# Start-up input loads moved from the ScalarE queue to the SP queue, and the first layer's query-weight rounding pulled ahead of the key/query product loop

A Trainium2 kernel in raw Bass, reviewed for correctness before it was run.

## The reference

~~~python
import numpy as np
import jax
import jax.numpy as jnp
def _softmax(x, axis=-1):
    return jax.nn.softmax(x, axis=axis)
def _gelu(x):
    return jax.nn.gelu(x, approximate=True)
def _silu(x):
    return jax.nn.silu(x)
def _sigmoid(x):
    return jax.nn.sigmoid(x)
def _layernorm(x, axis=-1, eps=1e-05):
    m = jnp.mean(x, axis=axis, keepdims=True)
    v = jnp.var(x, axis=axis, keepdims=True)
    return (x - m) / jnp.sqrt(v + eps)
def _scatter_add(tgt, idx, src, axis=0):
    return tgt.at[idx].add(src)
def _segment_sum(src, seg, n):
    return jax.ops.segment_sum(src, seg, n)
kernel_name = 'mk_xattn_ffn_d2_seqx_r8_1f17cd'
def setup_inputs(seed: int=0):
    np.random.seed(seed)
    _w = jnp.asarray
    def _rec_inputs():
        import jax
        import jax.numpy as jnp
        _rk = jax.random.key(seed)
        x = -7.109e-05 + 0.9999 * jax.random.normal(jax.random.fold_in(_rk, 1), (8, 128, 512), jnp.float32)
        _lenS = 128 - jax.random.randint(jax.random.fold_in(_rk, 7), (8,), 0, max(1, 128 // 4) + 1, jnp.int32)
        _lenS2 = 128 - jax.random.randint(jax.random.fold_in(_rk, 8), (8,), 0, max(1, 128 // 4) + 1, jnp.int32)
        _ctx_4096P = jax.random.normal(jax.random.fold_in(_rk, 11), (8, 16, 512), jnp.float32)
        _ctx_4096c = jax.random.dirichlet(jax.random.fold_in(_rk, 511), 0.3 * jnp.ones((16,), jnp.float32), (8, 128))
        _ctx_4096t = jnp.einsum('bsk,bkd->bsd', _ctx_4096c, _ctx_4096P)
        _ctx_4096t = _ctx_4096t * jax.lax.rsqrt(jnp.mean(jnp.square(_ctx_4096t)) + 1e-12) * 0.953939
        ctx_4096 = -2.6191e-05 + 0.999952 * (_ctx_4096t + 0.3 * jax.random.normal(jax.random.fold_in(_rk, 611), (8, 128, 512), jnp.float32))
        _validS = jnp.arange(128)[None, :] < _lenS[:, None]
        _validS2 = jnp.arange(128)[None, :] < _lenS2[:, None]
        _causal = jnp.tril(jnp.ones((128, 128), dtype=bool))
        mask_1x1xSxS2_ff0 = jnp.where(jnp.ones((1, 1, 128, 128), dtype=bool), 0.0, -1000000000.0).astype(jnp.float32)
        return (x, ctx_4096, mask_1x1xSxS2_ff0)
    x, ctx_4096, mask_1x1xSxS2_ff0 = _rec_inputs()
    def _L0_xattn_setup():
        import jax, jax.numpy as jnp
        import numpy as np
        TEXT_DIM = 512
        FEATURE_DIM = 512
        def _xavier_uniform(key, shape):
            fan_in, fan_out = (shape[1], shape[0])
            limit = float(np.sqrt(6.0 / (fan_in + fan_out)))
            return jax.random.uniform(key, shape, jnp.float32, -limit, limit)
        key = jax.random.key(seed)
        k1, k2, k3, k4 = jax.random.split(key, 4)
        text = jax.random.normal(k1, (8, 256, TEXT_DIM), jnp.float32)
        features = jax.random.normal(k2, (8, 72, FEATURE_DIM), jnp.float32)
        Wq = _xavier_uniform(k3, (FEATURE_DIM, TEXT_DIM))
        bq = jnp.zeros((FEATURE_DIM,), jnp.float32)
        Wk = _xavier_uniform(k4, (FEATURE_DIM, FEATURE_DIM))
        bk = jnp.zeros((FEATURE_DIM,), jnp.float32)
        return {'text': text, 'features': features, 'Wq': Wq, 'bq': bq, 'Wk': Wk, 'bk': bk}
    _L0_xattn_all = _L0_xattn_setup()
    _L0_xattn_in = {k: v for k, v in _L0_xattn_all.items() if k in ('Wq', 'bq', 'Wk', 'bk')}
    del _L0_xattn_all
    def _L0_ffn_setup():
        import jax, jax.numpy as jnp
        import numpy as np
        RANKS = (8, 16, 32, 64)
        TOPK = 1
        SCALING = 1.0 / 4
        key = jax.random.key(seed)
        ks = jax.random.split(key, 7)
        D_IN, D_OUT, MAX_R, N_RANKS = (512, 512, 64, len(RANKS))
        B_, S_ = (4, 256)
        return {'hidden_states': jax.random.normal(ks[0], (B_, S_, D_IN), jnp.float32), 'W': jax.random.normal(ks[1], (D_OUT, D_IN), jnp.float32) * 0.02, 'b': jax.random.normal(ks[2], (D_OUT,), jnp.float32) * 0.02, 'A': jax.random.normal(ks[3], (MAX_R, D_IN), jnp.float32) * 0.02, 'B': jnp.zeros((D_OUT, MAX_R), jnp.float32) + jax.random.normal(ks[4], (D_OUT, MAX_R), jnp.float32) * 0.02, 'gate_w': jax.random.normal(ks[5], (N_RANKS, D_IN), jnp.float32) * 0.02, 'gate_b': jax.random.normal(ks[6], (N_RANKS,), jnp.float32) * 0.02}
    _L0_ffn_all = _L0_ffn_setup()
    _L0_ffn_in = {k: v for k, v in _L0_ffn_all.items() if k in ('W', 'b', 'A', 'B', 'gate_w', 'gate_b')}
    del _L0_ffn_all
    def _L1_xattn_setup():
        import jax, jax.numpy as jnp
        import numpy as np
        NUM_HEADS = 32
        NUM_KV_HEADS = 8
        HEAD_DIM = 128
        HIDDEN = 512
        EPS = 1e-05
        def rmsnorm(x, w, eps=EPS):
            xf = x.astype(jnp.float32)
            var = jnp.mean(xf * xf, axis=-1, keepdims=True)
            return w * (xf * jax.lax.rsqrt(var + eps)).astype(x.dtype)
        key = jax.random.key(seed)
        ks = jax.random.split(key, 10)
        B, Q, KV = (1, 128, 6404)
        s = 1.0 / np.sqrt(HIDDEN)
        return {'hidden_states': jax.random.normal(ks[0], (B, Q, HIDDEN), jnp.float32), 'cross_attention_states': jax.random.normal(ks[1], (B, KV, HIDDEN), jnp.float32), 'attention_mask': jnp.zeros((B, 1, Q, KV), jnp.float32), 'q_proj_w': jax.random.normal(ks[2], (NUM_HEADS * HEAD_DIM, HIDDEN), jnp.float32) * s, 'k_proj_w': jax.random.normal(ks[3], (NUM_KV_HEADS * HEAD_DIM, HIDDEN), jnp.float32) * s, 'v_proj_w': jax.random.normal(ks[4], (NUM_KV_HEADS * HEAD_DIM, HIDDEN), jnp.float32) * s, 'o_proj_w': jax.random.normal(ks[5], (HIDDEN, NUM_HEADS * HEAD_DIM), jnp.float32) * s, 'q_norm_w': jnp.ones((HEAD_DIM,), jnp.float32), 'k_norm_w': jnp.ones((HEAD_DIM,), jnp.float32)}
    _L1_xattn_all = _L1_xattn_setup()
    _L1_xattn_in = {k: v for k, v in _L1_xattn_all.items() if k in ('q_proj_w', 'k_proj_w', 'v_proj_w', 'o_proj_w', 'q_norm_w', 'k_norm_w')}
    del _L1_xattn_all
    def _L1_ffn_setup():
        import jax, jax.numpy as jnp
        import numpy as np
        GROUP_SIZE = 128
        def dequantize(imatrix, scales, zeros, group_size, out_dtype):
            rs = jnp.repeat(scales, group_size, axis=0)
            rz = jnp.repeat(zeros, group_size, axis=0)
            return ((imatrix.astype(rs.dtype) - rz.astype(rs.dtype)) * rs).astype(out_dtype)
        key = jax.random.key(seed)
        ks = jax.random.split(key, 10)
        H, I, G = (512, 1792, GROUP_SIZE)
        B, S = (4, 256)
        x = jax.random.normal(ks[0], (B, S, H), dtype=jnp.float32)
        gate_w = jax.random.randint(ks[1], (H, I), 0, 16, dtype=jnp.int32)
        gate_z = jax.random.randint(ks[2], (H // G, I), 0, 16, dtype=jnp.int32)
        gate_s = jax.random.uniform(ks[3], (H // G, I), dtype=jnp.float32) * 0.01
        up_w = jax.random.randint(ks[4], (H, I), 0, 16, dtype=jnp.int32)
        up_z = jax.random.randint(ks[5], (H // G, I), 0, 16, dtype=jnp.int32)
        up_s = jax.random.uniform(ks[6], (H // G, I), dtype=jnp.float32) * 0.01
        down_w = jax.random.randint(ks[7], (I, H), 0, 16, dtype=jnp.int32)
        down_z = jax.random.randint(ks[8], (I // G, H), 0, 16, dtype=jnp.int32)
        down_s = jax.random.uniform(ks[9], (I // G, H), dtype=jnp.float32) * 0.01
        return {'x': x, 'gate_w': gate_w, 'gate_z': gate_z, 'gate_s': gate_s, 'up_w': up_w, 'up_z': up_z, 'up_s': up_s, 'down_w': down_w, 'down_z': down_z, 'down_s': down_s}
    _L1_ffn_all = _L1_ffn_setup()
    _L1_ffn_in = {k: v for k, v in _L1_ffn_all.items() if k in ('gate_w', 'gate_z', 'gate_s', 'up_w', 'up_z', 'up_s', 'down_w', 'down_z', 'down_s')}
    del _L1_ffn_all
    return {'x': x, 'ctx_4096': ctx_4096, 'mask_1x1xSxS2_ff0': mask_1x1xSxS2_ff0, 'L0_xattn_Wq': _L0_xattn_in['Wq'], 'L0_xattn_bq': _L0_xattn_in['bq'], 'L0_xattn_Wk': _L0_xattn_in['Wk'], 'L0_xattn_bk': _L0_xattn_in['bk'], 'L0_ffn_W': _L0_ffn_in['W'], 'L0_ffn_b': _L0_ffn_in['b'], 'L0_ffn_A': _L0_ffn_in['A'], 'L0_ffn_B': _L0_ffn_in['B'], 'L0_ffn_gate_w': _L0_ffn_in['gate_w'], 'L0_ffn_gate_b': _L0_ffn_in['gate_b'], 'L1_xattn_q_proj_w': _L1_xattn_in['q_proj_w'], 'L1_xattn_k_proj_w': _L1_xattn_in['k_proj_w'], 'L1_xattn_v_proj_w': _L1_xattn_in['v_proj_w'], 'L1_xattn_o_proj_w': _L1_xattn_in['o_proj_w'], 'L1_xattn_q_norm_w': _L1_xattn_in['q_norm_w'], 'L1_xattn_k_norm_w': _L1_xattn_in['k_norm_w'], 'L1_ffn_gate_w': _L1_ffn_in['gate_w'], 'L1_ffn_gate_z': _L1_ffn_in['gate_z'], 'L1_ffn_gate_s': _L1_ffn_in['gate_s'], 'L1_ffn_up_w': _L1_ffn_in['up_w'], 'L1_ffn_up_z': _L1_ffn_in['up_z'], 'L1_ffn_up_s': _L1_ffn_in['up_s'], 'L1_ffn_down_w': _L1_ffn_in['down_w'], 'L1_ffn_down_z': _L1_ffn_in['down_z'], 'L1_ffn_down_s': _L1_ffn_in['down_s']}
def reference(x, ctx_4096, mask_1x1xSxS2_ff0, L0_xattn_Wq, L0_xattn_bq, L0_xattn_Wk, L0_xattn_bk, L0_ffn_W, L0_ffn_b, L0_ffn_A, L0_ffn_B, L0_ffn_gate_w, L0_ffn_gate_b, L1_xattn_q_proj_w, L1_xattn_k_proj_w, L1_xattn_v_proj_w, L1_xattn_o_proj_w, L1_xattn_q_norm_w, L1_xattn_k_norm_w, L1_ffn_gate_w, L1_ffn_gate_z, L1_ffn_gate_s, L1_ffn_up_w, L1_ffn_up_z, L1_ffn_up_s, L1_ffn_down_w, L1_ffn_down_z, L1_ffn_down_s):
    import jax
    import jax.numpy as jnp
    def _L0_xattn_ref(text, features, Wq, bq, Wk, bk):
        import jax, jax.numpy as jnp
        import numpy as np
        TEXT_DIM = 512
        FEATURE_DIM = 512
        def _xavier_uniform(key, shape):
            fan_in, fan_out = (shape[1], shape[0])
            limit = float(np.sqrt(6.0 / (fan_in + fan_out)))
            return jax.random.uniform(key, shape, jnp.float32, -limit, limit)
        Q = jnp.einsum('btx,dx->btd', text, Wq) + bq
        K = jnp.einsum('bpx,dx->bpd', features, Wk) + bk
        scale = 1.0 / jnp.sqrt(jnp.asarray(K.shape[-1], K.dtype))
        scores = jnp.einsum('btd,bpd->btp', Q, K) * scale
        attn = jax.nn.softmax(scores, axis=-1)
        attended = jnp.einsum('btp,bpd->btd', attn, features)
        return attended
    def _L0_ffn_ref(hidden_states, W, b, A, B, gate_w, gate_b):
        import jax, jax.numpy as jnp
        import numpy as np
        RANKS = (8, 16, 32, 64)
        TOPK = 1
        SCALING = 1.0 / 4
        bsz, seq, d_in = hidden_states.shape
        out = jnp.einsum('bsd,od->bso', hidden_states, W) + b
        x = hidden_states.reshape(-1, d_in)
        scores = x @ gate_w.T + gate_b
        probs = jax.nn.softmax(scores, axis=-1)
        routing_weights, selected = jax.lax.top_k(probs, TOPK)
        routing_weights = routing_weights / jnp.sum(routing_weights, axis=-1, keepdims=True)
        lora_outputs = jnp.stack([x @ A[:r, :].T @ B[:, :r].T for r in RANKS], axis=1)
        sel = jnp.take_along_axis(lora_outputs, selected[:, :, None], axis=1)
        final = jnp.sum(sel * routing_weights[:, :, None], axis=1)
        return out + final.reshape(bsz, seq, -1)
    def _L1_xattn_ref(hidden_states, cross_attention_states, attention_mask, q_proj_w, k_proj_w, v_proj_w, o_proj_w, q_norm_w, k_norm_w):
        import jax, jax.numpy as jnp
        import numpy as np
        NUM_HEADS = 32
        NUM_KV_HEADS = 8
        HEAD_DIM = 128
        HIDDEN = 512
        EPS = 1e-05
        def rmsnorm(x, w, eps=EPS):
            xf = x.astype(jnp.float32)
            var = jnp.mean(xf * xf, axis=-1, keepdims=True)
            return w * (xf * jax.lax.rsqrt(var + eps)).astype(x.dtype)
        B, Q, _ = hidden_states.shape
        KV = cross_attention_states.shape[1]
        n_rep = NUM_HEADS // NUM_KV_HEADS
        q = (hidden_states @ q_proj_w.T).reshape(B, Q, NUM_HEADS, HEAD_DIM).transpose(0, 2, 1, 3)
        k = (cross_attention_states @ k_proj_w.T).reshape(B, KV, NUM_KV_HEADS, HEAD_DIM).transpose(0, 2, 1, 3)
        v = (cross_attention_states @ v_proj_w.T).reshape(B, KV, NUM_KV_HEADS, HEAD_DIM).transpose(0, 2, 1, 3)
        q = rmsnorm(q, q_norm_w)
        k = jnp.repeat(k, n_rep, axis=1)
        v = jnp.repeat(v, n_rep, axis=1)
        k = rmsnorm(k, k_norm_w)
        scale = 1.0 / np.sqrt(HEAD_DIM)
        scores = jnp.einsum('bhqd,bhkd->bhqk', q, k) * scale + attention_mask
        attn = jax.nn.softmax(scores.astype(jnp.float32), axis=-1).astype(q.dtype)
        out = jnp.einsum('bhqk,bhkd->bhqd', attn, v)
        out = out.transpose(0, 2, 1, 3).reshape(B, Q, NUM_HEADS * HEAD_DIM)
        return out @ o_proj_w.T
    def _L1_ffn_ref(x, gate_w, gate_z, gate_s, up_w, up_z, up_s, down_w, down_z, down_s):
        import jax, jax.numpy as jnp
        import numpy as np
        GROUP_SIZE = 128
        def dequantize(imatrix, scales, zeros, group_size, out_dtype):
            rs = jnp.repeat(scales, group_size, axis=0)
            rz = jnp.repeat(zeros, group_size, axis=0)
            return ((imatrix.astype(rs.dtype) - rz.astype(rs.dtype)) * rs).astype(out_dtype)
        dt = x.dtype
        gate_proj = dequantize(gate_w, gate_s, gate_z, GROUP_SIZE, dt)
        up_proj = dequantize(up_w, up_s, up_z, GROUP_SIZE, dt)
        down_proj = dequantize(down_w, down_s, down_z, GROUP_SIZE, dt)
        gate = jax.nn.silu(jnp.dot(x, gate_proj))
        up = jnp.dot(x, up_proj)
        return jnp.dot(gate * up, down_proj)
    x = x + _L0_xattn_ref(_layernorm(x, axis=-1), ctx_4096, L0_xattn_Wq, L0_xattn_bq, L0_xattn_Wk, L0_xattn_bk)
    x = x + _L0_ffn_ref(_layernorm(x, axis=-1), L0_ffn_W, L0_ffn_b, L0_ffn_A, L0_ffn_B, L0_ffn_gate_w, L0_ffn_gate_b)
    x = x + _L1_xattn_ref(_layernorm(x, axis=-1), ctx_4096, mask_1x1xSxS2_ff0, L1_xattn_q_proj_w, L1_xattn_k_proj_w, L1_xattn_v_proj_w, L1_xattn_o_proj_w, L1_xattn_q_norm_w, L1_xattn_k_norm_w)
    x = x + _L1_ffn_ref(_layernorm(x, axis=-1), L1_ffn_gate_w, L1_ffn_gate_z, L1_ffn_gate_s, L1_ffn_up_w, L1_ffn_up_z, L1_ffn_up_s, L1_ffn_down_w, L1_ffn_down_z, L1_ffn_down_s)
    return x
_drawn_inputs = setup_inputs
def setup_inputs(seed=0):
    import zlib
    import numpy as np
    out = dict(_drawn_inputs(seed))
    spreads = {'L0_xattn_bq': (0.0, 0.581),
     'L0_xattn_bk': (0.0, 0.8),
     'L1_xattn_q_norm_w': (1.0, 0.2),
     'L1_xattn_k_norm_w': (1.0, 0.2)}
    factors = {'L0_ffn_b': 4.759, 'L0_ffn_gate_w': 3.141, 'L0_ffn_gate_b': 8.0}
    for name, (base, spread) in spreads.items():
        noise = np.random.default_rng([zlib.crc32(name.encode()), seed]).standard_normal(out[name].shape)
        drawn = base * np.exp(spread * noise) if base else spread * noise
        out[name] = jnp.asarray(drawn.astype(out[name].dtype))
    for name, factor in factors.items():
        out[name] = (out[name] * factor).astype(out[name].dtype)
    return out
~~~

## The kernel before

This version passed the check below.

Parts that the change does not touch are left out, as marked.

~~~python
from contextlib import ExitStack
import concourse.bass as bass
from concourse import mybir
F32 = mybir.dt.float32
F32R = mybir.dt.float32r
I32 = mybir.dt.int32
ALU = mybir.AluOpType
ACT = mybir.ActivationFunctionType
AX_X = mybir.AxisListType.X
P = 128
T = 8
HALF = T // 2
D = 512
KT = D // P
TOK = T * P
NKV = 8
REP = 4
RANKS = (8, 16, 32, 64)
RMAX = RANKS[-1]
NR = len(RANKS)
F = 1792
UNITS = F // P
EPS = 1e-5
SCALE0 = 1.0 / float(D) ** 0.5
SCALE1 = 1.0 / float(P) ** 0.5
RING = 4
FIRST = 8
WQ0, WKEY, WFFN, WVAL = 12, 16, 24, 28
WGRP = 36
STEPS = NKV * T
DONE = T + STEPS
BODY = 2 * T
def cross_attention_ffn(nc, x, ctx, ctxT, wk0, wq0, bqk, wkey, wffn, wval, agT, bTb, gate_b, norm_w, mask,
                        wqo, ffn_w, ffn_z, up_s, gd_s, out):
    with ExitStack() as stack:
        def sb(name, shape, dt=F32):
            return stack.enter_context(nc.sbuf_tensor(name, shape, dt))
        def sem(name):
            return stack.enter_context(nc.semaphore(name))
        resid = sb("resid", [P, T, D])
        xnT_hi = sb("xnT_hi", [P, KT, TOK], F32R)
        xnT_lo = sb("xnT_lo", [P, KT, TOK], F32R)
# ... lines 43 to 56 left out
        ident = sb("ident", [P, P])
        mask_sb = sb("mask_sb", [P, P])
        mhalf = sb("mhalf", [P, T])
        eps = sb("eps", [P, T])
        bias = sb("bias", [P, 2 * KT])
        nw = sb("nw", [P, 2])
        wqk = sb("wqk", [P, 1])
        gb = sb("gb", [P, NR])
        gds = sb("gds", [P, UNITS, 2 * KT])
        gate_s = sb("gate_s", [P, 2, KT])
        down_s = sb("down_s", [P, 2, KT])
# ... lines 68 to 76 left out
        rinv = sb("rinv", [P, T])
        sc = sb("sc", [P, T, NR])
        pmax = sb("pmax", [P, T, NR])
        ind = sb("ind", [P, T, NR - 1])
        QUART = KT * TOK
        q0T = kv[:, 0:QUART].rearrange("p (m n) -> p m n", m=KT)
# ... lines 83 to 89 left out
        btb_sb = kv[0:RMAX + 1, o:o + D]
        ag_sb = kv[:, o + D:o + D + KT * (RMAX + NR)].rearrange("p (m n) -> p m n", m=KT)
        keyT = kv[:, 0:2 * QUART]
        val = kv[:, 2 * QUART:4 * QUART]
        UW = 3 * D
        GATE, UP, DOWN = (slice(k * D, (k + 1) * D) for k in range(3))
# ... lines 96 to 108 left out
        KQ_BANK = (0, 1, 2, 3, 6, 7)
        WQ_BUF, WO_BUF = (1, 2), (0, 3)
        def chunk_dst(c, part):
            if c < WQ0:
                k, h = c // 3, c % 3 - 1
                if h < 0:
                    return wbuf(0, part)[:, k, :]
                return (ctxT_hi, ctxT_lo)[part][:, k, h * D:(h + 1) * D]
            if c < WKEY:
                return wbuf(1, part)[:, c - WQ0, :]
            if c < WFFN:
                return wbuf((c - WKEY) // KT, part)[:, c % KT, :]
            if c < WVAL:
                return wbuf(0, part)[:, c - WFFN, :]
# ... lines 123 to 134 left out
        def over(col, n):
            return col.unsqueeze(2).to_broadcast([P, col.shape[1], n])
        def tile(t):
            return slice(t * P, (t + 1) * P)
        def ln_buf(k, t):
            return raw[:, t % RING, :] if k == 3 else (headT, score)[t % 2][:]
        def ln_bank(k, t):
            return bank[(4, 5, 0, 1, 4, 5, 7, 0)[t] if k == 3 else 4 + t % 2]
        LN_GROUPS = ((0, HALF), (HALF, T - 1), (T - 1, T))
        bank = [stack.enter_context(nc.psum_tensor(f"bank{i}", [P, D], F32)) for i in range(8)]
        s_first = [sem(f"first_loaded{i}") for i in range(FIRST)]
        s_raw = [sem(f"raw_loaded{i}") for i in range(RING)]
        s_x = [sem("x_loaded0"), sem("x_loaded1")]
        s_ctxn = sem("ctx_loaded")
        s_small = sem("small_loaded")
        s_lora = sem("lora_loaded")
        s_const = sem("const_ready")
# ... lines 152 to 157 left out
        s_ve = sem("ln_var_eps")
        s_rstd = sem("ln_rstd")
        s_xn = sem("ln_normed")
        s_xt = sem("ln_transposed")
        s_xhi = sem("ln_hi")
        s_xlo = sem("ln_lo")
        s_kq = sem("kq0_product")
        s_kqe = sem("kq0_copied")
        s_sc0 = sem("scores0")
        s_mx0 = sem("max0")
        s_nm0 = sem("negmax0")
        s_ex0 = sem("exp0")
        s_ri0 = sem("rinv0")
        s_pt0 = sem("probs0_transposed")
        s_pe0 = sem("probs0_copied")
        s_pv0 = sem("pv0")
        s_at0 = sem("attended0")
        s_ka = sem("key_product")
        s_ks = sem("key_squares")
        s_km = sem("key_meansq")
        s_kr = sem("key_rms")
        s_kn = sem("key_normed")
        s_kt = sem("key_transposed")
        s_ke = sem("key_copied")
        s_h = sem("lora_down_product")
        s_rt = sem("routing_chain")
        s_ht = sem("lora_transposed")
        s_one = sem("ones_row")
        s_he = sem("lora_copied")
        s_w = sem("ffn0_product")
        s_add = sem("resid_added")
        s_v = sem("value_product")
        s_ve1 = sem("value_copied")
        s_a = sem("q_product")
        s_sq = sem("q_squares")
        s_ms = sem("q_meansq")
        s_rr = sem("q_rms")
        s_qn = sem("q_normed")
        s_b = sem("q_transposed")
        s_qt = sem("q_copied")
        s_c = sem("scores")
        s_sm = sem("masked")
        s_mx = sem("negmax")
        s_ex = sem("exp")
        s_ri = sem("rinv")
        s_pn = sem("probs_normed")
        s_d = sem("probs_transposed")
        s_pt = sem("probs_copied")
        s_ptl = sem("probs_lo")
        s_vh = sem("step_values_hi")
        s_vl = sem("step_values_lo")
        s_e = sem("pv")
        s_ah = sem("attended_hi")
        s_al = sem("attended_lo")
        s_f = sem("out_product")
        s_uw = [sem("unit_loaded0"), sem("unit_loaded1")]
        s_us = sem("unit_up_zero_sub")
        s_um = sem("unit_up_scaled")
        s_uh = sem("unit_up_hi")
        s_ul = sem("unit_up_lo")
        s_ug = sem("unit_gate_ready")
        s_ud = sem("unit_down_ready")
        s_gs = sem("gate_scales")
        s_ds = sem("down_scales")
        s_gp = sem("gate_product")
        s_g0 = sem("gate_scaled")
        s_ga = sem("gate_half_summed")
        s_gc = sem("gate_summed")
        s_u = sem("up_product")
        s_si = sem("silu")
        s_hm = sem("hidden")
        s_hh = sem("hidden_hi")
        s_hl = sem("hidden_lo")
        s_dn = sem("down_product")
        s_acc = sem("down_summed")
        s_ot = sem("sum_transposed")
        s_out = sem("stored")
        block = stack.enter_context(nc.Block())
        def lo_done(eng, c):
            if isinstance(c, int) and c < WQ0 and c % 3:
                eng.wait_ge(s_loc, c - c // 3)
            elif isinstance(c, int) and c < WQ0:
                eng.wait_ge(s_lo, c // 3 + 1)
            else:
                eng.wait_ge(s_lo, c - WQ0 + KT + 1)
        def at(p, k):
            return k if p is None else BODY * p + k
        def unit_at(p, k):
            return k if p is None else 2 * p + k
        gate1 = (headT, sq)
        @block.sync
        def _(sp):
            def load(c, src):
                if c >= FIRST + RING:
                    lo_done(sp, c - RING)
                sp.dma_start(chunk_raw(c), src).then_inc(s_first[c] if c < FIRST else s_raw[c % RING], 16)
            for k in range(KT):
                load(3 * k, wk0[k])
                for h in range(2):
                    load(3 * k + 1 + h, ctxT[k, :, h * D:(h + 1) * D])
            for c in range(WQ0, WGRP):
                w, c0 = [(w, c0) for w, c0 in ((wq0, WQ0), (wkey, WKEY), (wffn, WFFN), (wval, WVAL))
                         if c >= c0][-1]
                load(c, w[c - c0])
                if c == WKEY - 1:
                    sp.dma_start(ctxn, ctx.rearrange("b p d -> p b d")).then_inc(s_ctxn, 16)
                if c == WFFN - 1:
                    sp.wait_ge(s_pv0, T)
                    sp.dma_start(ag_sb, agT).then_inc(s_lora, 16)
                    sp.dma_start(btb_sb, bTb).then_inc(s_lora, 16)
            for k in range(2 * KT):
                load(WGRP + k, wqo[k])
            def next_group_chunk(i, p):
                c = WGRP + T + i
                lo_done(sp, WGRP + T + at(p, i) - RING)
                sp.dma_start(raw[:, c % RING, :], wqo[T + i if p is None else BODY * p + (T + i)]).then_inc(s_raw[c % RING], 16)
            with sp.Fori(0, STEPS // BODY - 1) as p:
                for j in range(BODY):
                    next_group_chunk(j, p)
            for i in range(STEPS - BODY, STEPS - T):
                next_group_chunk(i, None)
            def load_unit(i, par):
                for which, src in ((0, ffn_w[i]), (1, ffn_z[bass.ds(i, 1), :].to_broadcast([P, UW])),
                                   (2, up_s[bass.ds(i, 1), :].to_broadcast([P, D]))):
                    dst = unit_raw(par, which)
                    sp.dma_start(dst if which == 2 else dst.bitcast(I32), src).then_inc(s_uw[par], 16)
            for par in range(2):
                sp.wait_ge(s_c, T * -(-(par + 1) * (2 * UW + D) // TOK))
                load_unit(par, par)
            with sp.Fori(0, UNITS // 2 - 1) as p:
                for u in range(2):
                    sp.wait_ge(s_ud, 2 * p + u + 1)
                    sp.wait_ge(s_ul, 2 * p + u + 1)
                    load_unit(2 * p + u + 2, u)
            for t in range(T):
                sp.wait_ge(s_add, DONE + t + 1)
                sp.dma_start(out[t], resid[:, t, :]).then_inc(s_out, 16)
            sp.wait_ge(s_out, 16 * T)
        @block.gpsimd
        def _(pool):
            pool.memset(ident[:], 0.0).then_inc(s_const, 1)
            pool.memset(mhalf[:], -0.5).then_inc(s_const, 1)
            pool.memset(eps[:], EPS).then_inc(s_const, 1)
            pool.wait_ge(s_const, 1)
            pool.affine_select(out=ident[:], in_=ident[:], compare_op=ALU.not_equal, fill=1.0, base=0,
                               pattern=[[-1, P]], channel_multiplier=1).then_inc(s_const, 1)
            pool.wait_ge(s_const, 4)
            def lo(c, n=None):
                pool.wait_ge(s_hi, (c if n is None else n) + 1)
                pool.tensor_tensor(chunk_dst(c, 1), chunk_raw(c), as32(chunk_dst(c, 0)),
                                   ALU.subtract).then_inc(s_lo, 1)
            def ln_rstd(k, h):
                n = 2 * k + h
                first, end = LN_GROUPS[h] if k == 3 else (HALF * h, HALF * (h + 1))
                cols, size = slice(first, end), end - first
                pool.wait_ge(s_ag, T * k + end)
                pool.tensor_tensor(veps[:, cols], mv[:, cols, 1], eps[:, 0:size], ALU.add).then_inc(s_ve, 1)
                pool.wait_ge(s_ve, n + 1)
                pool.tensor_tensor(rstd[:, cols], veps[:, cols], mhalf[:, 0:size], ALU.pow).then_inc(s_rstd, 1)
            def rms_of(par, n, s_in, s_mid, s_done):
                pool.wait_ge(s_in, n)
                pool.tensor_tensor(msq[:, par, :], ssq[:, par, :], eps[:, 0:REP], ALU.add).then_inc(s_mid, 1)
                pool.wait_ge(s_mid, n)
                pool.tensor_tensor(rms[:, par, :], msq[:, par, :], mhalf[:, 0:REP], ALU.pow).then_inc(s_done, 1)
            for k in range(2):
                lo(3 * k)
            ln_rstd(0, 0)
            lo(3 * 2)
            ln_rstd(0, 1)
            lo(3 * 3)
            for c in range(WQ0, WFFN):
                lo(c)
            ln_rstd(1, 0)
            for m in range(2 * T):
                rms_of(m % 2, m + 1, s_ks, s_km, s_kr)
                if m == 1:
                    ln_rstd(1, 1)
                if T + 1 <= m < T + 1 + KT:
                    lo(WFFN + m - (T + 1))
            for c in range(WVAL, WVAL + 2 * KT):
                lo(c)
            for h in range(2):
                ln_rstd(2, h)
            for c in range(WGRP, WGRP + KT):
                lo(c)
            def up_scale(i, p):
                n, par = unit_at(p, i), i % 2
                pool.wait_ge(s_us, n + 1)
                pool.tensor_tensor(unit_raw(par, 0)[:, UP], unit_raw(par, 1)[:, UP], unit_raw(par, 2), ALU.mult)\
                    .then_inc(s_um, 1)
            def up_lo(i, p):
                n, par = unit_at(p, i), i % 2
                pool.wait_ge(s_uh, n + 1)
                pool.tensor_tensor(unit_w(par, 2), unit_raw(par, 0)[:, UP], as32(unit_w(par, 1)), ALU.subtract)\
                    .then_inc(s_ul, 1)
            def hidden_lo(i, p, h):
                n, par = unit_at(p, i), i % 2
                pool.wait_ge(s_hh, 2 * n + h + 1)
                pool.tensor_tensor(unit_h(par, 1)[:, h * D:(h + 1) * D], norm[:, h, :],
                                   as32(unit_h(par, 0)[:, h * D:(h + 1) * D]), ALU.subtract).then_inc(s_hl, 1)
            def gate_add(i, p, h):
                g = (score, prob)[h]
                pool.wait_ge(s_g0, 2 * (2 * unit_at(p, i) + h) + 2)
                pool.tensor_tensor(g[:], g[:], gate1[h][:], ALU.add).then_inc(s_ga, 1)
            def unit(i, p):
                more = p is not None or i < UNITS - 1
                gate_add(i, p, 0)
                if i >= 1:
                    hidden_lo(i - 1, p, 1)
                if more:
                    up_scale(i + 1, p)
                gate_add(i, p, 1)
                hidden_lo(i, p, 0)
                if more:
                    up_lo(i + 1, p)
            def step(j, p):
                if 0 <= j + 3 and (p is not None or j + 3 < STEPS):
                    i = j + 3
                    rms_of(0, at(p, i) + 1, s_sq, s_ms, s_rr)
                if 0 <= j + 2 and (p is not None or j + 2 < STEPS):
                    i = j + 2
                    pool.wait_ge(s_ri, at(p, i) + 1)
                    pool.tensor_tensor(heads(prob[:]), heads(prob[:]), over(rinv[:, 0:REP], P), ALU.mult)\
                        .then_inc(s_pn, 1)
                if j == -1:
                    for c in range(WGRP + KT, WGRP + 2 * KT):
                        lo(c)
                if j >= 0 and (p is not None or j < STEPS - T):
                    lo(WGRP + T + j, WGRP + T + at(p, j))
            for j in range(-3, 0):
                step(j, None)
            with pool.Fori(0, STEPS // BODY - 1) as p:
                for j in range(BODY):
                    step(j, p)
            for j in range(STEPS - BODY, STEPS):
                step(j, None)
                if j == STEPS - 7:
                    up_scale(0, None)
                if j == STEPS - 5:
                    up_lo(0, None)
                    up_scale(1, None)
                if j == STEPS - 3:
                    up_lo(1, None)
                if j == STEPS - 4:
                    ln_rstd(3, 0)
            ln_rstd(3, 1)
            ln_rstd(3, 2)
            for h in range(2):
                gate_add(0, None, h)
            hidden_lo(0, None, 0)
            unit(1, None)
            with pool.Fori(0, UNITS // 2 - 2) as p:
                for u in range(2):
                    unit(u + 2, p)
            for i in range(UNITS - 2, UNITS):
                unit(i, None)
            hidden_lo(UNITS - 1, None, 1)
        @block.scalar
        def _(act):
            act.dma_start(resid[:, 0:HALF, :], x[0:HALF].rearrange("b p d -> p b d")).then_inc(s_x[0], 16)
            act.dma_start(resid[:, HALF:T, :], x[HALF:T].rearrange("b p d -> p b d")).then_inc(s_x[1], 16)
            act.dma_start(bias[:], bqk).then_inc(s_small, 16)
            act.dma_start(nw[:], norm_w).then_inc(s_small, 16)
            act.dma_start(mask_sb[:], mask).then_inc(s_small, 16)
            act.dma_start(gb[:], gate_b.to_broadcast([P, NR])).then_inc(s_small, 16)
            act.dma_start(gds[:], gd_s).then_inc(s_small, 16)
            def hi(c, p=None):
                turn = (c - FIRST) // RING if p is None else (c - FIRST) // RING + p * (BODY // RING)
                if c < FIRST:
                    act.wait_ge(s_first[c], 16)
                else:
                    act.wait_ge(s_raw[c % RING], 16 * (turn + 1))
                act.activation(chunk_dst(c, 0), chunk_raw(c), ACT.Copy).then_inc(s_hi, 1)
            def ln_hi(k, t, keep=False):
                n = T * k + t
                act.wait_ge(s_xt, n + 1)
                src = ln_bank(k, t)[:].rearrange("p (m n) -> p m n", m=KT)
                if keep:
                    act.activation(xnT32[:, :, tile(t)], src, ACT.Copy)
                act.activation(xnT_hi[:, :, tile(t)], src, ACT.Copy).then_inc(s_xhi, 1)
            for c in range(WQ0):
                hi(c)
            act.wait_ge(s_small, 80)
            for n in range(4 * KT):
                m, h = (n % (2 * KT)) // 2, n % 2
                is_q = n // (2 * KT)
                act.wait_ge(s_kq, n + 1)
                dst = (k0T, q0T)[is_q]
                act.activation(dst[:, m, h * D:(h + 1) * D], bank[KQ_BANK[n % 6]][:], ACT.Identity,
                               bias=bias[:, KT * (1 - is_q) + m:KT * (1 - is_q) + m + 1]).then_inc(s_kqe, 1)
                if n < T:
                    ln_hi(0, n)
                if 2 <= n < 2 + KT:
                    hi(WQ0 + n - 2)
                if 2 * KT <= n < 3 * KT:
                    hi(WKEY + n - 2 * KT)
            for c in range(WKEY + KT, WFFN):
                hi(c)
            p0 = norm[:].rearrange("p a n -> p (a n)")
            for b in range(T):
                act.wait_ge(s_nm0, b // HALF + 1)
                act.activation(p0[:, tile(b)], bank[4 + b // HALF][:, tile(b % HALF)], ACT.Exp,
                               bias=nmax[:, b:b + 1], scale=SCALE0, accum_out=rsum[:, b:b + 1]).then_inc(s_ex0, 1)
            for h in range(2):
                act.wait_ge(s_pt0, HALF * (h + 1))
                act.activation((headT, sq)[h][:], bank[6 + h][:], ACT.Copy).then_inc(s_pe0, 1)
            def squares(src, par, s_done):
                for h in range(REP):
                    done = act.activation(sq[:, tile(h)], src[:, tile(h)], ACT.Square, scale=float(P) ** -0.5,
                                          accum_out=ssq[:, par, h:h + 1])
                done.then_inc(s_done, 1)
            act.wait_ge(s_wqk, 1)
            act.wait_ge(s_pv0, T)
            for m in range(2 * T + 2):
                if m < 2 * T:
                    act.wait_ge(s_ka, m + 1)
                    if m >= 2:
                        act.wait_ge(s_kr, m - 1)
                    if m >= 1:
                        act.wait_ge(s_ks, m)
                    squares(bank[6 + m % 2], m % 2, s_ks)
                if 5 <= m < 5 + T:
                    ln_hi(1, m - 5, keep=True)
                if m >= 2:
                    n = m - 2
                    act.wait_ge(s_kt, n + 1)
                    g0 = REP * (n // T)
                    act.activation(keyT.rearrange("p (g n) -> p g n", g=NKV)[:, g0:g0 + REP, tile(n % T)],
                                   heads(bank[2 + n % 2][:]), ACT.Copy, scale=wqk[:, 0:1]).then_inc(s_ke, 1)
                if T + 1 <= m < T + 1 + KT:
                    hi(WFFN + m - (T + 1))
            for c in range(WVAL, WVAL + KT):
                if c == WVAL:
                    act.wait_ge(s_ka, 2 * T)
                hi(c)
            for h in range(2):
                act.wait_ge(s_ht, HALF * (h + 1))
                act.activation(hmT[0:RMAX, h * D:(h + 1) * D], bank[4 + h][0:RMAX, :], ACT.Copy).then_inc(s_he, 1)
            act.wait_ge(s_w, T)
            for c in range(WVAL + KT, WGRP):
                hi(c)
            def copy_values(m):
                act.wait_ge(s_v, m + 1)
                vb, t = divmod(m, T)
                act.activation(val[:, t * NKV * P + vb * D:t * NKV * P + (vb + 1) * D], bank[6 + m % 2][:],
                               ACT.Copy).then_inc(s_ve1, 1)
            for m in range(2 * T - 3):
                copy_values(m)
                if 4 <= m < 4 + T:
                    ln_hi(2, m - 4)
                if T <= m < T + KT:
                    hi(WGRP + m - T)
            def step(j, p):
                def valid(k):
                    return 0 <= k and (p is not None or k < STEPS)
                if valid(j + 1):
                    i = j + 1
                    g = i // T if p is None else 2 * p + i // T
                    if i >= 1 or p is not None:
                        act.wait_ge(s_e, at(p, i))
                    act.activation(vcur_hi[:], val[:, bass.ds(g * P + (i % T) * NKV * P, P)], ACT.Copy)\
                        .then_inc(s_vh, 1)
                if valid(j + 2):
                    act.wait_ge(s_b, at(p, j + 2) + 1)
                    act.activation(headT[:], bank[1][:], ACT.Copy).then_inc(s_qt, 1)
                if valid(j + 3):
                    act.wait_ge(s_a, at(p, j + 3) + 1)
                    squares(bank[0], 0, s_sq)
                if valid(j + 1):
                    act.wait_ge(s_d, at(p, j + 1) + 1)
                    act.activation(probT_hi[:], bank[3][:], ACT.Copy).then_inc(s_pt, 1)
                if valid(j + 2):
                    i = j + 2
                    act.wait_ge(s_mx, at(p, i) + 1)
                    act.wait_ge(s_d, at(p, i))
                    for h in range(REP):
                        done = act.activation(prob[:, tile(h)], score[:, tile(h)], ACT.Exp, bias=nmax[:, h:h + 1],
                                              accum_out=rsum[:, h:h + 1])
                    done.then_inc(s_ex, 1)
                if j == -1:
                    copy_values(2 * T - 1)
                    for c in range(WGRP + KT, WGRP + 2 * KT):
                        hi(c)
                if j >= 0 and (p is not None or j < STEPS - T):
                    if j % T == KT:
                        act.wait_ge(s_f, at(p, j - KT) + 1)
                    hi(WGRP + T + j, p)
                if valid(j + 1):
                    act.wait_ge(s_e, at(p, j + 1) + 1)
                    act.activation(aoT_hi[:], bank[6][:], ACT.Copy).then_inc(s_ah, 1)
            def up_hi(i, p):
                n, par = unit_at(p, i), i % 2
                act.wait_ge(s_um, n + 1)
                if i >= 2:
# ... lines 552 to 585 left out
            def gate_scales(i, p):
                act.activation(gate_s[:, i % 2, :], gds[:, bass.ds(unit_at(p, i), 1), 0:KT], ACT.Copy)\
                    .then_inc(s_gs, 1)
            def down_scales(i, p):
                act.activation(down_s[:, i % 2, :], gds[:, bass.ds(unit_at(p, i), 1), KT:2 * KT], ACT.Copy)\
                    .then_inc(s_ds, 1)
            def hidden_hi(i, p, h):
# ... lines 593 to 630 left out
        def _(dve):
            def ln_tile_stats(t):
                dve.bn_stats(st[:, t, :], resid[:, t, :]).then_inc(s_st, 1)
            def ln_stats(k, h, first=None, end=None, done=0):
                first, end = HALF * h if first is None else first, HALF * (h + 1) if end is None else end
# ... lines 636 to 640 left out
            def ln_norm(k, t):
# ... lines 642 to 645 left out
                if n >= ring and not (k == 3 and t < ring):
                    dve.wait_ge(s_xt, n - ring + 1)
                dve.tensor_scalar(ln_buf(k, t), resid[:, t, :], mv[:, t, 0:1], rstd[:, t:t + 1],
                                  ALU.subtract, ALU.mult).then_inc(s_xn, 1)
            def ln_lo(k, t):
# ... lines 651 to 658 left out
            for k in range(KT):
                for h in range(2):
                    ctx_lo(3 * k + 1 + h)
                if k in (1, 2):
                    dve.wait_ge(s_x[k - 1], 16)
                    ln_stats(0, k - 1)
            dve.wait_ge(s_small, 80)
            dve.tensor_tensor(wqk[:], nw[:, 0:1], nw[:, 1:2], ALU.mult).then_inc(s_wqk, 1)
            for t in range(T + 1):
                if t < T:
# ... lines 669 to 671 left out
            for h in range(2):
                cols = slice(HALF * h, HALF * (h + 1))
                dve.wait_ge(s_sc0, HALF * (h + 1))
                dve.tensor_reduce(rinv[:, cols], heads(bank[4 + h][:]), AX_X, ALU.max).then_inc(s_mx0, 1)
# ... lines 676 to 678 left out
            for h in range(2):
                cols = slice(HALF * h, HALF * (h + 1))
                dve.wait_ge(s_ex0, HALF * (h + 1))
                dve.reciprocal(rinv[:, cols], rsum[:, cols]).then_inc(s_ri0, 1)
            for b in range(T):
                dve.wait_ge(s_ri0, b // HALF + 1)
                dve.wait_ge(s_pv0, b + 1)
                dve.scalar_tensor_tensor(out=resid[:, b, :], in0=bank[b % 4][:], scalar=rinv[:, b:b + 1],
                                         in1=resid[:, b, :], op0=ALU.mult, op1=ALU.add).then_inc(s_at0, 1)
                if b % HALF == HALF - 1:
                    dve.wait_ge(s_at0, b + 1)
# ... lines 690 to 703 left out
            for h in range(2):
                cols = slice(HALF * h, HALF * (h + 1))
                src = bank[6 + h][:, 0:HALF * (RMAX + NR)].rearrange("p (b n) -> p b n", b=HALF)
                dve.wait_ge(s_h, HALF * (h + 1))
                dve.tensor_copy(hs[:, cols, :], src[:, :, 0:RMAX])
                dve.tensor_tensor(sc[:, cols, :], src[:, :, RMAX:RMAX + NR],
                                  gb[:].unsqueeze(1).to_broadcast([P, HALF, NR]), ALU.add).then_inc(s_rt, 1)
            dve.wait_ge(s_rt, 2)
            dve.tensor_copy(pmax[:, :, 0], sc[:, :, 0]).then_inc(s_rt, 1)
            for r in range(1, NR):
                dve.wait_ge(s_rt, 2 + r)
                dve.tensor_tensor(pmax[:, :, r], pmax[:, :, r - 1], sc[:, :, r], ALU.max).then_inc(s_rt, 1)
            dve.wait_ge(s_rt, 2 + NR)
            dve.tensor_tensor(ind[:], pmax[:, :, 0:NR - 1],
                              pmax[:, :, NR - 1:NR].to_broadcast([P, T, NR - 1]), ALU.is_lt).then_inc(s_rt, 1)
            dve.wait_ge(s_rt, 3 + NR)
            for r in range(1, NR):
                rows = slice(RANKS[r - 1], RANKS[r])
                dve.tensor_tensor(hs[:, :, rows], hs[:, :, rows],
                                  ind[:, :, r - 1:r].to_broadcast([P, T, RANKS[r] - RANKS[r - 1]]), ALU.mult)\
                    .then_inc(s_rt, 1)
            for t in range(T):
                dve.wait_ge(s_w, t + 1)
                dve.tensor_tensor(resid[:, t, :], bank[t % 4][:], resid[:, t, :], ALU.add).then_inc(s_add, 1)
                if t % HALF == HALF - 1:
                    dve.wait_ge(s_add, t + 1)
# ... lines 730 to 735 left out
            def add_out(j, p):
                dve.wait_ge(s_f, at(p, j) + 1)
                dve.tensor_tensor(resid[:, j % T, :], bank[7][:], resid[:, j % T, :], ALU.add).then_inc(s_add, 1)
            def step(j, p):
                def valid(k):
# ... lines 741 to 747 left out
                if valid(j + 2):
# ... lines 749 to 751 left out
                    dve.scalar_tensor_tensor(out=heads(score[:]), in0=heads(bank[2][:]), scalar=SCALE1,
                                             in1=mask_sb[:].unsqueeze(1).to_broadcast([P, REP, P]),
                                             op0=ALU.mult, op1=ALU.add).then_inc(s_sm, 1)
                    dve.wait_ge(s_sm, at(p, i) + 1)
# ... lines 756 to 833 left out
            def add_down(i, p, h, c):
                if i < 0:
                    return
                n, dst, scale = unit_at(p, i), accT[:, c, h * D:(h + 1) * D], down_s[:, i % 2, c:c + 1]
                if h == 0 and c == 0:
                    dve.wait_ge(s_ds, n + 1)
                dve.wait_ge(s_dn, T * n + HALF * h + c + 1)
                if i == 0 and p is None:
                    dve.tensor_scalar(dst, bank[4 + c % 2][:], scale, None, ALU.mult).then_inc(s_acc, 1)
                else:
                    dve.scalar_tensor_tensor(out=dst, in0=bank[4 + c % 2][:], scalar=scale, in1=dst,
                                             op0=ALU.mult, op1=ALU.add).then_inc(s_acc, 1)
            def unit(i, p):
# ... lines 847 to 888 left out
            for t in range(T):
                dve.wait_ge(s_ot, t + 1)
                dve.tensor_tensor(resid[:, t, :], bank[t % 4][:], resid[:, t, :], ALU.add).then_inc(s_add, 1)
        @block.tensor
        def _(pe):
            def three(dst, l_hi, l_lo, r_hi, r_lo, first, last):
                pe.matmul(dst, l_hi, r_hi, start=first, stop=False)
                pe.matmul(dst, l_hi, r_lo, start=False, stop=False)
                return pe.matmul(dst, l_lo, r_hi, start=False, stop=last)
            def ln_transpose(k, t):
                n = T * k + t
# ... lines 900 to 927 left out
            for n in range(6, 4 * KT):
                if n == 2 * KT:
                    lo_done(pe, WKEY - 1)
                    pe.wait_ge(s_xlo, T)
                pe.wait_ge(s_kqe, n - 5)
# ... lines 933 to 957 left out
            for m in range(2 * T + 2):
                if m < 2 * T:
                    kb, t = divmod(m, T)
                    if t == 0:
                        lo_done(pe, WKEY + KT * (kb + 1) - 1)
                    if m >= 2:
                        pe.wait_ge(s_kn, m - 1)
# ... lines 965 to 986 left out
            for t in range(T):
                for k in range(KT):
                    c = (t % HALF) * (RMAX + NR)
                    done = pe.matmul(bank[6 + t // HALF][:, c:c + RMAX + NR], xnT32[:, k, tile(t)], ag_sb[:, k, :],
                                     start=(k == 0), stop=(k == KT - 1))
                done.then_inc(s_h, 1)
# ... lines 993 to 995 left out
            for t in range(2, HALF):
                dense(t)
            pe.wait_ge(s_rt, 3 + NR + NR - 1)
            for t in range(T):
                pe.transpose(bank[4 + t // HALF][0:RMAX, tile(t % HALF)], hs[:, t, :], ident[:]).then_inc(s_ht, 1)
# ... lines 1001 to 1166 left out
def _program(nc, shapes):
    args = {n: nc.dram_tensor(f"in_{n}_dram", s, d, kind="ExternalInput").ap() for n, s, d in shapes}
    args["out"] = nc.dram_tensor("out_0_dram", (T, P, D), F32, kind="ExternalOutput").ap()
    cross_attention_ffn(nc, **args)
def kernel(**inputs):
# ... lines 1172 to 1183 left out
    laid = {
# ... lines 1185 to 1188 left out
        "wq0": rows(a["L0_xattn_Wq"]).reshape(KT, P, D),
        "bqk": np.concatenate([a["L0_xattn_bq"].reshape(KT, P).T, a["L0_xattn_bk"].reshape(KT, P).T], 1),
        "wkey": blocks(rows(a["L1_xattn_k_proj_w"]), D).reshape(2 * KT, P, D),
        "wffn": rows(a["L0_ffn_W"]).reshape(KT, P, D),
        "wval": blocks(rows(a["L1_xattn_v_proj_w"]), D).reshape(2 * KT, P, D),
        "agT": rows(np.concatenate([a["L0_ffn_A"], a["L0_ffn_gate_w"]], 0))
            .reshape(KT, P, RMAX + NR).transpose(1, 0, 2),
        "bTb": np.concatenate([rows(a["L0_ffn_B"]), a["L0_ffn_b"][None]], 0),
        "gate_b": a["L0_ffn_gate_b"][None],
        "norm_w": np.stack([a["L1_xattn_q_norm_w"], a["L1_xattn_k_norm_w"]], 1),
        "mask": a["mask_1x1xSxS2_ff0"][0, 0],
        "wqo": np.concatenate([blocks(rows(a["L1_xattn_q_proj_w"]), D),
                               rows(a["L1_xattn_o_proj_w"]).reshape(NKV, REP, P, D)], 1).reshape(-1, P, D),
# ... lines 1202 to 1205 left out
        "up_s": unit_rows(a["L1_ffn_up_s"]),
        "gd_s": np.concatenate([a["L1_ffn_gate_s"].reshape(KT, UNITS, P).transpose(2, 1, 0),
                                a["L1_ffn_down_s"].reshape(UNITS, KT, P).transpose(2, 0, 1)], 2),
    }
# ... lines 1210 to 1215 left out
~~~

## The change

The residual halves and the five small constant tensors are now issued by SP, placed among the weight and context chunk loads, so ScalarE can begin rounding chunks without first issuing seven DMAs. ScalarE also rounds the four `wq0` chunks directly after the first twelve, instead of interleaving them with the evacuation of the first key products. This is meant to shorten the start of the kernel and keep the product loop free of extra copies. Semaphores, counts and destinations are kept as they were.

~~~diff
--- before.py
+++ after.py
@@ -254,8 +254,14 @@
             for k in range(KT):
                 load(3 * k, wk0[k])
                 for h in range(2):
                     load(3 * k + 1 + h, ctxT[k, :, h * D:(h + 1) * D])
+                if k in (1, 2):
+                    half = slice(HALF * (k - 1), HALF * k)
+                    sp.dma_start(resid[:, half, :], x[half].rearrange("b p d -> p b d")).then_inc(s_x[k - 1], 16)
+            for dst, src in ((bias, bqk), (nw, norm_w), (mask_sb, mask), (gb, gate_b.to_broadcast([P, NR])),
+                             (gds, gd_s)):
+                sp.dma_start(dst[:], src).then_inc(s_small, 16)
             for c in range(WQ0, WGRP):
                 w, c0 = [(w, c0) for w, c0 in ((wq0, WQ0), (wkey, WKEY), (wffn, WFFN), (wval, WVAL))
                          if c >= c0][-1]
                 load(c, w[c - c0])
@@ -413,15 +419,8 @@
                 unit(i, None)
             hidden_lo(UNITS - 1, None, 1)
         @block.scalar
         def _(act):
-            act.dma_start(resid[:, 0:HALF, :], x[0:HALF].rearrange("b p d -> p b d")).then_inc(s_x[0], 16)
-            act.dma_start(resid[:, HALF:T, :], x[HALF:T].rearrange("b p d -> p b d")).then_inc(s_x[1], 16)
-            act.dma_start(bias[:], bqk).then_inc(s_small, 16)
-            act.dma_start(nw[:], norm_w).then_inc(s_small, 16)
-            act.dma_start(mask_sb[:], mask).then_inc(s_small, 16)
-            act.dma_start(gb[:], gate_b.to_broadcast([P, NR])).then_inc(s_small, 16)
-            act.dma_start(gds[:], gd_s).then_inc(s_small, 16)
             def hi(c, p=None):
                 turn = (c - FIRST) // RING if p is None else (c - FIRST) // RING + p * (BODY // RING)
                 if c < FIRST:
                     act.wait_ge(s_first[c], 16)
@@ -434,9 +433,9 @@
                 src = ln_bank(k, t)[:].rearrange("p (m n) -> p m n", m=KT)
                 if keep:
                     act.activation(xnT32[:, :, tile(t)], src, ACT.Copy)
                 act.activation(xnT_hi[:, :, tile(t)], src, ACT.Copy).then_inc(s_xhi, 1)
-            for c in range(WQ0):
+            for c in range(WKEY):
                 hi(c)
             act.wait_ge(s_small, 80)
             for n in range(4 * KT):
                 m, h = (n % (2 * KT)) // 2, n % 2
@@ -446,10 +445,8 @@
                 act.activation(dst[:, m, h * D:(h + 1) * D], bank[KQ_BANK[n % 6]][:], ACT.Identity,
                                bias=bias[:, KT * (1 - is_q) + m:KT * (1 - is_q) + m + 1]).then_inc(s_kqe, 1)
                 if n < T:
                     ln_hi(0, n)
-                if 2 <= n < 2 + KT:
-                    hi(WQ0 + n - 2)
                 if 2 * KT <= n < 3 * KT:
                     hi(WKEY + n - 2 * KT)
             for c in range(WKEY + KT, WFFN):
                 hi(c)
~~~

## The check

The check is the build for the chip, then a run in the instruction-level simulator with its race detector on. The run must end, and the outputs must be finite and agree with the reference within bounds. The ways it can end:

A. it passes
B. a data race: two accesses to the same memory (SBUF, PSUM or DRAM) that nothing orders, a PSUM bank conflict among them
C. a semaphore race: a wait that different increments can meet, or an increment or clear that is not ordered with a wait and can change what the wait sees
D. deadlock or hang: instructions wait on each other for ever, whether the build finds the cycle, the simulator stops, or the run times out
E. NaN or inf turns up in an output or on the way
F. wrong values: finite, but they differ from the reference by more than the check allows
G. a read of memory that was never written or still holds another tile's data, or an access out of bounds
H. the build refuses the kernel: no space, an operand or instruction that the hardware rules do not allow, or a check of the builder such as low-precision accumulation
I. the chip stops the program with an error

## The review, before the run

**Semaphore counts of the moved loads.** `s_x[0]` and `s_x[1]` each still get one DMA of 16, and VectorE waits for 16 on each. `s_small` gets five DMAs, 80 in all. Both its shown waits, on ScalarE and on VectorE before `wqk`, ask for 80, so a partial count satisfies neither. Slices are unchanged: `half` is 0:4 for k=1 and 4:8 for k=2.

**Deadlock at start-up.** This is the first thing to test, because ScalarE now blocks on chunks 12 to 15 before it evacuates any product.
- SP has no wait before chunk 12, since `load` waits only when `c >= FIRST + RING` (12). Chunks 0–11, both residual halves and all small tensors are therefore issued unconditionally.
- Chunk 12 needs `s_loc >= 6`, which is `ctx_lo` of chunks 1, 2, 4, 5, 7 and 8. VectorE waits for `s_x[0]` before chunk 7, and that load is already issued.
- Chunk 13 needs `s_lo >= 4`: GpSimd's `lo(0)`, `lo(3)`, `lo(6)` and `lo(9)`, with `ln_rstd(0, 0)` and `ln_rstd(0, 1)` between them. Those need `s_ag` at 4 and 8, from VectorE statistics that depend only on `s_x`.
- Chunks 14 and 15 need `s_loc` 7 and 8, which follow `hi(10)` and `hi(11)`.
- None of these visible waits asks for a product, a transpose or a ScalarE copy later than `hi(11)`. No cycle appears.

**Order of `s_hi`.** The sequence was 0–11, then 12–15 inside the loop at n=2..5, then 16 onward. It is now 0–15, then 16–19 at n=8..11, then 20–23. The index order is the same, no chunk is lost or repeated, and `lo(c)` waiting for `c + 1` still matches.

**Raw ring.** `hi(12)` waits for `s_raw[0] >= 32`, its second load. That load is issued only after `ctx_lo(8)`, and so after `hi(8)`. `load(16)` waits for `s_lo >= 5`, which is `lo(12)`, so slot 0 is not overwritten while in use.

**Destination of the early rounding.** Chunks 12–15 go to `wbuf(1, ·)`. The visible early products use `wbuf(0, ·)` for chunks 0, 3, 6 and 9. TensorE turns to the query weights at `n == 2 * KT`, behind `lo_done(pe, WKEY - 1)`, which is `s_lo >= 8`: four key-weight remainders plus four query ones. That wait is unchanged.

**Least trusted place.** `hi(12)` used to follow `s_kq >= 3`, which should imply that the first weight remainders were finished. It now follows only `s_loc >= 6`, which does not order `lo(0)` on GpSimd. If `chunk_raw(0..7)` were laid over `wbuf(1)`, `hi(12)` would overwrite bytes that `lo(0)` still reads.

The definitions of `chunk_raw` and `wbuf` are not shown. Eight chunks of `D` are 4096 words, exactly one `QUART` of `kv`, and two quarters of `kv` are unused by `q0T` and `k0T` at this time. A quarter of `kv` is the likelier home, and `wbuf(1)` would then be separate storage. The size alone does not settle it, since both parts of one `wbuf` are also 4096 words.

**Lost transitive order.** `lo(12)` and `load(16)` formerly also implied three finished products. The only visible things they touch are `wbuf(1, 0)`, `wbuf(1, 1)` and the ring, and none of these is used by the early key products. The `ctxn` load still follows `load(15)`, with `s_lo >= 4` and `s_loc >= 8` already waited for, so it has the ordering it had before.

**Other points.**
- `bias` is read only after `s_small` reaches 80. The visible uses of `resid` come after `s_x`. No uninitialised read is introduced.
- The moved transfers are plain copies without a cast, and SP issues hardware-generated DMAs just as ScalarE does (the Trainium skill, "DMA: Bandwidth & Descriptors"). Build rules do not change.
- No arithmetic, dtype or PSUM bank assignment changes. The product loop only loses four copies.

Chances: A 89%, B 5%, C 1%, D 2%, E 0.5%, F 1%, G 0.5%, H 0.5%, I 0.5%.

Forecast: A.

## The result

The version passed the check.

## Which parts matter

Each of these was run through the same check:

- the change without its part at lines 258 to 258 (from `for c in range(WQ0, WGRP):`) of the kernel before: deadlocked ("DeadlockException: Deadlock detected! / simulate(): machine quiescent with 33 timeline(s) still parked — deadlock: /   core 0 I-1036: parked on SemWait { wait: SyncWait { sync_type: semaphore, id: 108, ant_name: Some("raw_loaded0"), wait_mode: sem_ge_imm, wait_value: Some(32), wait_reg: None }, receive_overhead_ns: 8 }")
- the change without its part at lines 417 to 423 (from `act.dma_start(resid[:, 0:HALF, :], x[0:HALF].rearrange("b p d -> p b d`) of the kernel before: failed with a data race ("RaceCondition: Single-core race (core 0) / WRITE(resid) without proper synchronization with prior op WRITE(resid) that updates x_loaded0 to 16, but this WRITE only waited on x_loaded0 >= 0. Both are SDMA packets (numbered per (queue, engine) ring, over the whole run, in the order their producers registered them): prior is packets on HWDGE queue of Activation (qActDynamicHW) engines 0,1,2,3,4,5,6,7,8,9,10,11,12,13,14,15 (#0 on engine 0); current is packets on HWDGE queue of SP (qSPDynamicHW) engines 0,1,2,3,4,5,6,7,8,9,10,11,12,13,14,15 (#6 on engine 0): ")
- the change without its part at lines 438 to 438 (from `for c in range(WQ0):`) of the kernel before: deadlocked ("DeadlockException: Deadlock detected! / simulate(): machine quiescent with 33 timeline(s) still parked — deadlock: /   core 0 I-1076: parked on SemWait { wait: SyncWait { sync_type: semaphore, id: 130, ant_name: Some("kq0_product"), wait_mode: sem_ge_imm, wait_value: Some(9), wait_reg: None }, receive_overhead_ns: 8 }")

## Why

The change moves seven loads to SP and makes ScalarE round chunks 12–15 before it evacuates any product. Its main risk is a cycle among SP, ScalarE, VectorE and GpSimd at start-up.

**The residual loads come early enough on SP.** In code order SP issues chunks 0–5, the first half of `resid`, chunks 6–8, the second half, chunks 9–11, the small tensors, and then chunk 12.
- The first SP wait is at chunk 12, because `load` waits only when `c >= FIRST + RING`.
- There `lo_done` asks for `s_loc >= 6`, the remainder of chunk 8. VectorE reaches that only after `dve.wait_ge(s_x[k - 1], 16)` at k=1.
- The load that feeds that wait sits before `load(12)`, so the chain closes forwards.

The run without the SP insertion shows that the chain is real, and the pass shows that this placement is early enough. In that run nothing raised `s_x`, and an instruction stayed parked on `raw_loaded0` at 32. In the shown code that is `hi(12)`, since `turn` is 1 and the wait is 16·2. Behind it, by the counts in the code, VectorE stops with `s_loc` at 4 and SP waits for 6.

By the same counts, issuing the first half after `load(12)` would close the cycle. So would issuing the second half after `load(13)`, because `load(13)` needs `lo(9)`, which stands after `ln_rstd(0, 1)`. Neither placement was run.

**Each residual half is loaded once.** SP now loads it, and ScalarE's loads are gone. With ScalarE's lines kept, the detector reported two writes of `resid`, one from the Activation queue and one from the SP queue, that only `x_loaded0 >= 0` separated. Two loads onto one semaphore would also have let a wait for 16 pass on a mixture of increments.

**`s_small` still means what it did.** Five increments of 16 make 80, and both shown waits ask for 80. SP issues all five before `load(12)`, so ScalarE's wait after `hi(15)` does not depend on anything later in SP's queue.

**The `wq0` chunks are rounded exactly once, in index order.** `lo(c)` waits for `s_hi` at `c + 1`, so the order of `hi` calls is part of the protocol. `for c in range(WKEY)` replaces the four calls taken out of the product loop.

With the range left at `WQ0`, `s_hi` stops at 12. GpSimd's `lo(12)` waits for 13, and TensorE at `n == 2 * KT` waits for `s_lo >= 8`. ScalarE, at n=8, waits for `s_kq` to reach 9. That run parked on `kq0_product` at 9, as the count gives.

The opposite slip is to keep both the wider range and the calls in the loop. It would push `s_hi` four ahead, and `lo(16)` could read a chunk not yet rounded. This was not run.

**Ring slots.** `load(16)` waits for `lo(12)`, which waits for `hi(12)`, so slot 0 is free before it is refilled.

**Not settled.** `hi(12)` no longer follows `s_kq >= 3`, and no visible line orders it after `lo(0)`. The race-free pass shows that its write to `wbuf(1, 0)` does not clash with reads of the first raw chunks. The definitions of `chunk_raw` and `wbuf` are left out, so the evidence does not say whether separate storage or an order in other lines is the reason. The change with the two loop lines kept was not run. No timing is shown, so whether the start became shorter is unknown.

## On a chip

The pass leaves open whether the move saves any time on a chip: the Trainium skill's "DMA: Bandwidth & Descriptors" says that loads from SP and ScalarE run on the same 16 engines and that spreading them saves only sequencer issue time. For completion, the waits for the full 16 and 80 match that page's rule, so no new completion hazard is visible in the code. No chip run is shown.

## The review in hindsight

The forecast of A was right. The step that decided it was the start-up trace: "VectorE waits for `s_x[0]` before chunk 7, and that load is already issued." The run without the SP insertion parked on `raw_loaded0` at 32, the wait that this chain predicts. That `s_hi` must count all four `wq0` chunks was confirmed in the same way by the run that stopped at `kq0_product` 9.

One step is loose: "VectorE statistics that depend only on `s_x`". VectorE works in program order, so the first half's statistics also stand behind the `ctx_lo` calls of chunks 1, 2, 4 and 5, and the second half's behind those of 7 and 8. This does no harm, because SP issues all those chunks without a wait and ScalarE rounds them before chunk 12, but a full cycle hunt should list them.

The doubt about `hi(12)` and `lo(0)` was fairly placed and fairly priced, given that the definitions of the two buffers are left out. The review could also have counted how late SP may issue each residual half. That margin is the useful number: before `load(12)` for the first half and before `load(13)` for the second.

## What to carry to other kernels

When loads move from one issuing engine to another, go through the waits in the new queue from the first on and check that every load which a wait depends on, through all the other engines, is issued before it. Remove the old issue in the same change: two loads of one destination on two queues, with no semaphore wait between them, are an unordered pair of writes. When a counted call is pulled out of a loop, check that each index still runs once and in the same order, because a missing call can leave a later wait on that count unmet, or let another index's increment meet it.
